# A change to a kernel

A Trainium2 kernel in raw Bass. Each change is traced through the code before it is run; then its result is given, and at the end why.

## The inputs

From the reference program:

~~~python
kernel_name = 'mk_flamingo_gated_d1_seqx_r8_055a3b'
~~~

The reference program's inputs, by name, type and shape:

~~~text
x: float32 [4, 256, 256]
ctx_2048: float32 [4, 256, 256]
g_xattn: float32 [1]
g_ffn: float32 [1]
L0_xattn_ln_w: float32 [256]
L0_xattn_ln_b: float32 [256]
L0_xattn_wq: float32 [2048, 256]
L0_xattn_wq_scale: float32 []
L0_xattn_q_in_scale: float32 [256]
L0_xattn_wqx: float32 [2048, 256]
L0_xattn_wqx_scale: float32 []
L0_xattn_qx_in_scale: float32 [256]
L0_xattn_wk: float32 [1024, 256]
L0_xattn_wk_scale: float32 []
L0_xattn_k_in_scale: float32 [256]
L0_xattn_wv: float32 [1024, 256]
L0_xattn_wv_scale: float32 []
L0_xattn_v_in_scale: float32 [256]
L0_xattn_w_kv_x: float32 [2048, 256]
L0_xattn_qln_w: float32 [128]
L0_xattn_qln_b: float32 [128]
L0_xattn_kln_w: float32 [128]
L0_xattn_kln_b: float32 [128]
L0_xattn_qxln_w: float32 [128]
L0_xattn_qxln_b: float32 [128]
L0_xattn_kxln_w: float32 [128]
L0_xattn_kxln_b: float32 [128]
L0_xattn_wproj: float32 [256, 4096]
L0_xattn_proj_w_scale: float32 []
L0_xattn_proj_in_scale: float32 []
L0_xattn_proj_smooth: float32 [4096]
L0_ffn_w_gate: float32 [256, 8]
L0_ffn_w1: float32 [8, 256, 512]
L0_ffn_w3: float32 [8, 256, 512]
L0_ffn_w2: float32 [8, 512, 256]
~~~

## The kernel

This version passes the check below. Parts that the changes do not touch are left out, as marked.

~~~python
from collections import namedtuple
from contextlib import ExitStack
import concourse.bass as bass
from concourse import mybir
P = 128
F32, F32R = mybir.dt.float32, mybir.dt.float32r
BF16, F16, I16 = mybir.dt.bfloat16, mybir.dt.float16, mybir.dt.int16
ALU = mybir.AluOpType
ACT = mybir.ActivationFunctionType
AX = mybir.AxisListType.X
EPS = 1e-5
FP8_MAX = 448.0
GRID = 2.0 ** -8
CLIP = FP8_MAX * GRID
ROUND7 = 1.5 * 2.0 ** 23 * 2.0 ** 7
ROWS = 1.5 * 2.0 ** 23 * P
C_LNW, C_LNB, C_INS, C_HLN, C_SMOOTH, C_SCAL = 0, 2, 4, 12, 20, 52
N_COLS = 60
S_WQ, S_WQX, S_WK, S_WV, S_PROJ, S_PIN, S_GX, S_GF = range(8)
# ... lines 20 to 28 stand in the diff
    KT = H // P
    ST = S // P
    D = P
    G = 8
    BLK = 8 * D
    NC_C = 6
    HC = 2 * S
    es = ExitStack()
    with es:
        def sb(name, shape, dt=F32):
            return es.enter_context(nc.sbuf_tensor(name, shape, dt))
        def sem(name):
# ... lines 41 to 46 stand in the diff
        stat6 = sb("stat6", [P, NT, 6])
        mv = sb("mv", [P, NT, 2])
        lnr = sb("lnr", [P, NT])
        ln_mr = sb("ln_mr", [P, NT])
        in_scale = sb("in_scale", [P, 8])
# ... lines 52 to 60 stand in the diff
        x1_mv = sb("x1_mv", [P, NT, 2])
        x1_rstd = sb("x1_rstd", [P, NT])
# ... lines 63 to 71 stand in the diff
        rstd = sb("rstd", [P, ST, 8])
        shared = sb("shared", [P, 2 * 2 * S + 3 * HC])
        qk = shared[:, 2 * 2 * S:]
        ctx_raw = shared[:, 0:KT * T].rearrange("p (k t) -> p k t", k=KT)
        qk_hi = sb("qk_hi", [P, 2, 3 * HC], F32R)
        qk_lo = sb("qk_lo", [P, 2, 3 * HC], F32R)
        v_hi = sb("v_hi", [P, B, ST, 2 * D], F32R)
        v_lo = sb("v_lo", [P, B, ST, 2 * D], F32R)
        nmax = sb("nmax", [P, 2, 2])
        psumm = sb("psumm", [P, 2, 2])
        rsum = sb("rsum", [P, 2, 2])
        probs = shared[:, 0:2 * 2 * S].rearrange("p (s t) -> p s t", s=2)
        pt_hi = sb("pt_hi", [P, ST * 2, S], F32R)
        pt_lo = sb("pt_lo", [P, ST * 2, S], F32R)
        y_bf = sb("y_bf", [P, 2, 2 * S], BF16)
        y16 = sb("y16", [P, 2, 2 * S], F16)
        cq = sb("cq", [P, 2, 2, 2 * S], F32R)
        gate = sb("gate", [P, 4])
        pj_a, pj_b = bank("pj_a"), bank("pj_b")
        s_bank = [bank("s_0"), bank("s_1")]
        t_bank = [bank("t_0"), route.bank]
        o_bank, acc_bank = bank("o_bank"), bank("acc_bank")
        cols_loaded = sem("cols_loaded")
        x_loaded = [sem(f"x_loaded_{c}") for c in range(3)]
# ... lines 96 to 106 left out
        pj_done, stats_ready, var_eps, rstd_ready, normq_done, normkv_done = (
            sem("pj_done"), sem("stats_ready"), sem("var_eps"), sem("rstd_ready"),
# ... lines 109 to 117 left out
        out_done, acc_read = sem("out_done"), sem("acc_read")
# ... lines 119 to 126 left out
        U = B * G
        pt_bank, hd_bank = t_bank
        E = route.gate_w.shape[2]
        T_LANE, T_BEFORE = firsts[0], firsts[-1]
        xnT = [start[:, b * KT * S:(b + 1) * KT * S].rearrange("p (k t) -> p k t", k=KT) for b in range(B)]
# ... lines 132 to 134 left out
        def input_tile(n):
            c = min(n // 8, 2)
            i, w = n - 8 * c, (chunks[c][1] - chunks[c][0]) * P
            typ, k = (i // KT, i % KT) if c < 2 else (i % 4, i // 4)
            if c < 2:
                return c, typ * KT + k, t_bank[c][:, k * w:(k + 1) * w], homes[c].bitcast(BF16)[:, i * w:(i + 1) * w]
            return c, typ * KT + k, t_bank[k][:], (y_bf, y16)[i % 2][:, i // 2 % 2, :].bitcast(BF16)
        def input_part(m):
            c = min(m // 4, 2)
            t = slice(chunks[c][0] * P, chunks[c][1] * P)
            if c < 2:
                h = homes[c][:, m % 4 * HC // 2:(m % 4 + 1) * HC // 2]
                return 2 * m + 2, h.bitcast(BF16), h.bitcast(F16), xq[:, m % 4, :, t]
            i = m - 8
            h = (y_bf, y16)[i % 2][:, i // 2 % 2, :]
            return 17 + i, h.bitcast(BF16), h.bitcast(F16), xq[:, i % 4, i // 4:i // 4 + 1, t]
        def above(value, least):
            return not isinstance(value, int) or value > least
        def below(unit):
            return not isinstance(unit, int) or unit < U
# ... lines 155 to 157 left out
        block = es.enter_context(nc.Block())
        def steps(step):
            for u in range(1, U):
                step(u // B, u // B % 2, u % B)
        @block.sync
        def _(sp):
# ... lines 164 to 166 left out
            def load_w(g):
                for blk, src, at, n in ((0, wq_v, g * 2 * D, 2), (2, wq_v, g * 2 * D + 2 * G * D, 2),
                                        (4, wq_v, g * D + 4 * G * D, 1), (7, wq_v, g * D + 5 * G * D, 1),
                                        (5, wkv_v, g * D, 1), (6, wkv_v, g * D + G * D, 1)):
                    sp.dma_start(w_raw[:, :, blk * D:(blk + n) * D],
                                 src[:, :, bass.ds(at, n * D)]).then_inc(w_loaded, 16)
            def load_wp(g):
                for a in range(2):
                    sp.dma_start(wp_raw[:, 2 * a:2 * a + 2, :],
                                 wp_v[:, bass.ds(g * 2 + a * 2 * G, 2), :]).then_inc(wp_loaded, 16)
            def load_x(c):
                t = slice(*chunks[c])
                sp.dma_start(acc[:, t], x.rearrange("b (s p) h -> p (b s) h", p=P)[:, t]).then_inc(x_loaded[c], 16)
            def load_ctx(c):
                t = slice(chunks[c][0] * P, chunks[c][1] * P)
                sp.dma_start(ctx_raw[:, :, t], ctxT.rearrange("(k p) t -> p k t", p=P)[:, :, t]).then_inc(ctx_loaded[c], 16)
            load_x(0)
            sp.dma_start(col[:], cols).then_inc(cols_loaded, 16)
            sp.dma_start(ident[:], eye).then_inc(cols_loaded, 16)
            load_x(1)
            load_w(0)
            load_ctx(0)
            load_ctx(1)
            load_x(2)
            load_ctx(2)
            load_wp(0)
            with sp.Fori(1, G) as g:
                sp.wait_ge(w_ready, g)
                sp.sem_inc(sync_gate, 1)
                load_w(g)
                sp.wait_ge(wp_ready, g)
                sp.sem_inc(sync_gate, 1)
                load_wp(g)
            sp.dma_start(route.gate_w[:], w_gate.rearrange("(k p) e -> p k e", p=P)).then_inc(route.gw_loaded, 16)
# ... lines 201 to 212 stand in the diff
                n = 2 * v + st if free is None else free
                t0 = (b * ST + st) * P
                if above(n, 0):
                    pe.wait_ge(normq_done, n)
                for typ, c0 in ((0, 0), (1, 2 * D)):
                    for i, (k, part) in enumerate(((0, 0), (0, 1), (1, 0), (1, 1))):
                        m = pe.matmul(to[:, c0:c0 + 2 * D], xq[:, typ, k, t0:t0 + P],
                                      w_ring[:, par, part, k, c0:c0 + 2 * D], start=i == 0, stop=i == 3)
                m.then_inc(pj_done, 1)
            def project_kv(v, par, b, st, to=pj_b, free=None):
                n = 2 * v + st if free is None else free
                t0 = (b * ST + st) * P
                if above(n, 0):
                    pe.wait_ge(normkv_done, n)
                for typ, c0, o0 in ((2, 4 * D, 0), (3, 7 * D, 3 * D)):
                    for i, (k, part) in enumerate(((0, 0), (0, 1), (1, 0), (1, 1))):
                        pe.matmul(to[:, o0:o0 + D], xq[:, typ, k, t0:t0 + P],
                                  w_ring[:, par, part, k, c0:c0 + D], start=i == 0, stop=i == 3)
                trio = [(k, c, part) for k in range(KT) for c, part in ((ctx_hi, 0), (ctx_hi, 1), (ctx_lo, 0))]
                for i, (k, c, part) in enumerate(trio):
                    m = pe.matmul(to[:, D:3 * D], c[:, k, t0:t0 + P], w_ring[:, par, part, k, 5 * D:7 * D],
                                  start=i == 0, stop=i == len(trio) - 1)
                m.then_inc(pj_done, 1)
            def scores(u, b, a, st):
# ... lines 237 to 245 left out
                for h in range(2):
                    qc = a * HC + h * S + st * P
                    for i, (l, r) in enumerate(((qk_hi, qk_hi), (qk_hi, qk_lo), (qk_lo, qk_hi))):
# ... lines 249 to 251 left out
            def turn_probs(u, a, st):
# ... lines 253 to 256 left out
                for kt in range(ST):
                    for h in range(2):
                        c = (kt * 2 + h) * P
                        m = pe.transpose(pt_bank[:, c:c + P], probs[:, st, h * S + kt * P:h * S + (kt + 1) * P], ident[:])
                m.then_inc(pt_done, 1)
            def turn_heads(u, b, i, to=hd_bank):
# ... lines 263 to 266 left out
                for j, blk in enumerate(((0, 1), (4, 5), (2, 3))[i]):
                    for st in range(ST):
                        c = (j * ST + st) * P
                        m = pe.transpose(to[:, c:c + P], qn[:, b % 2, st, blk * D:(blk + 1) * D], ident[:])
                m.then_inc(tq_done, 1)
            def values(u, b, a):
# ... lines 273 to 277 left out
                for i, (kt, l, r) in enumerate(trio):
# ... lines 279 to 282 left out
            def out_project(g, par, b, u, st):
# ... lines 284 to 290 left out
                for a in range(2):
                    for h in range(2):
                        for part in range(2):
                            m = pe.matmul(acc_bank[:, st * H:(st + 1) * H],
                                          cq[:, b % 2, a, h * S + st * P:h * S + (st + 1) * P],
                                          wp_ring[:, par, part, 2 * a + h, :], start=n == 0, stop=n == 7)
                            n += 1
                if st == ST - 1:
                    m.then_inc(out_done, 1)
            def turn_input(c):
# ... lines 301 to 303 left out
                for k in range(KT):
                    for j, t in enumerate(range(*chunks[c])):
                        to = t_bank[c][:, (k * 2 + j) * P:(k * 2 + j + 1) * P] if c < 2 else t_bank[k][:, j * P:(j + 1) * P]
                        m = pe.transpose(to, acc[:, t, k * P:(k + 1) * P], ident[:])
# ... lines 308 to 386 left out
            turn_probs(U - 1, 1, 0)
            out_project(G - 1, 1, B - 2, U - 2, 1)
            turn_probs(U - 1, 1, 1)
            values(U - 1, B - 1, 1)
            def turn_hat(b):
# ... lines 392 to 395 left out
                for k in range(KT):
                    for st in range(ST):
                        c = (k * ST + st) * P
                        m = pe.transpose(to[:, c:c + P], acc[:, b * ST + st, k * P:(k + 1) * P], ident[:])
                m.then_inc(xnt_turned, 1)
            def logits(b):
                pe.wait_ge(xnt_ready, b + 1)
                for st in range(ST):
                    t = b * ST + st
                    for k in range(KT):
                        m = pe.matmul(route.bank[:, t * E:(t + 1) * E], xnT[b][:, k, st * P:(st + 1) * P], route.gate_w[:, k, :],
                                      start=k == 0, stop=k == KT - 1)
# ... lines 408 to 416 left out
            for st in range(ST):
                out_project(G - 1, 1, B - 1, U - 1, st)
            turn_hat(2)
            pe.wait_ge(aff_done, 3 * U)
            pe.wait_ge(route.gw_loaded, 32)
# ... lines 422 to 425 left out
            pe.wait_ge(route.tables_cast, 3)
# ... lines 427 to 434 left out
            pe.matmul(route.bank[:, 2 * NT * E:(2 * NT + 1) * E], route.ones[:], route.bias[:],
                      start=False, stop=True).then_inc(route.ranked, 1)
        @block.scalar
        def _(act):
            def square_q(v, st, src=pj_a):
                act.wait_ge(pj_done, 2 * (2 * v + st) + 1)
# ... lines 441 to 443 left out
            def square_kv(v, b, st, src=pj_b):
                act.wait_ge(pj_done, 2 * (2 * v + st) + 2)
# ... lines 446 to 450 left out
                act.copy(v_hi[:, b, st, :], src[:, 2 * D:4 * D]).then_inc(stats_ready, 1)
# ... lines 452 to 460 left out
            def probs_hi(u, a, st):
                act.wait_ge(pt_done, 4 * u + 2 * a + st + 1)
                act.copy(pt_hi[:, :, st * P:(st + 1) * P],
                         pt_bank[:].rearrange("p (n s) -> p n s", n=4)).then_inc(pthi_done, 1)
            def affine(u, i, src=hd_bank):
                act.wait_ge(tq_done, 3 * u + i + 1)
                at = (0, 2 * HC, HC)[i]
                for w, c0, n in (((0, 0, HC),), ((2, 0, S), (3, S, S)), ((1, 0, HC),))[i]:
                    m = act.activation(qk[:, at + c0:at + c0 + n], src[:, c0:c0 + n], ACT.Identity,
                                       scale=head_w[:, 2 * w:2 * w + 1], bias=head_w[:, 2 * w + 1:2 * w + 2])
                m.then_inc(aff_done, 1)
            def smooth(g, u, a):
                n = 2 * u + a
                act.wait_ge(pv_done, n + 1)
                if not isinstance(n, int):
                    act.sem_inc(act_gate, 1)
                if above(n, 1):
                    act.wait_ge(clip_done, n - 1)
                    if not isinstance(n, int):
                        act.sem_inc(act_gate, 1)
                for h in range(2):
                    m = act.activation(y_bf[:, a, h * S:(h + 1) * S], o_bank[:, h * S:(h + 1) * S], ACT.Copy,
                                       scale=inv_smooth[:, bass.ds(g * 2 + a * 16 + h, 1)])
                m.then_inc(o_read, 1)
            def weights_hi(g, par, c):
# ... lines 486 to 489 left out
                if c == 0 and g > 1:
                    act.wait_ge(pj_done, 16 * (g - 1))
                k, c0 = c // 2, (c % 2) * BLK // 2
                act.copy(w_ring[:, par, 0, k, c0:c0 + BLK // 2], w_raw[:, k, c0:c0 + BLK // 2]).then_inc(w_hi_done, 1)
            act.wait_ge(cols_loaded, 32)
            act.activation(gate[:, 0:1], col[:, C_SCAL + S_GX:C_SCAL + S_GX + 1], ACT.Tanh).then_inc(gated, 1)
            act.activation(route.fgate[:], col[:, C_SCAL + S_GF:C_SCAL + S_GF + 1], ACT.Tanh).then_inc(route.f_gated, 1)
# ... lines 497 to 503 left out
            def split_ctx(c):
                act.wait_ge(ctx_loaded[c], 16)
                t = slice(chunks[c][0] * P, chunks[c][1] * P)
                act.copy(ctx_hi[:, :, t], ctx_raw[:, :, t]).then_inc(ctx_hi_done, 1)
# ... lines 508 to 529 left out
            for t in range(*chunks[2]):
                m = act.activation(acc[:, t, :], acc[:, t, :], ACT.Identity, scale=lnr[:, t:t + 1], bias=ln_mr[:, t:t + 1])
# ... lines 532 to 594 left out
            act.wait_ge(route.gw_loaded, 32)
            act.copy(route.before[:], route.table[:, T_BEFORE:T_BEFORE + P]).then_inc(route.tables_cast, 1)
            probs_hi(U - 1, 1, 0)
            probs_hi(U - 1, 1, 1)
            smooth(G - 1, U - 1, 1)
            def hat_copy(b):
                act.wait_ge(xnt_turned, b + 1)
                act.copy(xnT[b].rearrange("p k t -> p (k t)"), (pj_a, pj_b)[b % 2][:]).then_inc(xnt_ready, 1)
# ... lines 603 to 613 left out
        def _(dve):
# ... lines 615 to 659 left out
            def accumulate(u, b):
                dve.wait_ge(out_done, u + 1)
                a = acc[:, b * ST:(b + 1) * ST, :].rearrange("p s h -> p (s h)")
# ... lines 663 to 666 left out
            def x1_tiles(b):
# ... lines 668 to 670 left out
                dve.wait_ge(acc_read, U - B + b + 1)
                for t in tiles:
                    dve.scalar_tensor_tensor(x1[:, t, :], acc[:, t, :], attn_gate[:, 0:1], x1[:, t, :],
# ... lines 674 to 680 left out
            def x1_normalise(b):
                dve.wait_ge(x1_rstd_ready, b + 1)
                for t in range(b * ST, (b + 1) * ST):
                    dve.tensor_scalar(acc[:, t, :], x1[:, t, :], x1_mv[:, t, 0:1], x1_rstd[:, t:t + 1],
                                      ALU.subtract, ALU.mult).then_inc(row_norm, 1)
            def sum_weights(g, k):
# ... lines 687 to 689 left out
                dve.wait_ge(w_summed, KT * g + (1 - k if g == 0 else k) + 1)
                dve.tensor_scalar(w_mean[:, k], w_sum[:, k], -1.0 / D, None, ALU.mult).then_inc(w_meaned, 1)
            def centre_weights(g, k, blocks):
                dve.wait_ge(w_meaned, KT * g + (1 - k if g == 0 else k) + 1)
# ... lines 694 to 701 left out
            def weights_lo(g, par, c):
                dve.wait_ge(w_hi_done, 4 * g + ((c + 2) % 4 if g == 0 else c) + 1)
                k, c0 = c // 2, (c % 2) * BLK // 2
                m = dve.tensor_tensor(w_ring[:, par, 1, k, c0:c0 + BLK // 2], w_raw[:, k, c0:c0 + BLK // 2],
                                      w_ring[:, par, 0, k, c0:c0 + BLK // 2].bitcast(F32), ALU.subtract)
                if c == (1 if g == 0 else 3):
                    m.then_inc(w_ready, 1)
            def row_stats(c):
                tiles = range(*chunks[c])
                dve.wait_ge(x_loaded[c], 16)
                for t in tiles:
                    dve.bn_stats(stat6[:, t, :], acc[:, t, :]).then_inc(ln_chain, 1)
# ... lines 714 to 717 left out
            def row_normalise(c):
                dve.wait_ge(ln_rstd, c + 1)
                for t in range(*chunks[c]):
                    m = dve.tensor_scalar(acc[:, t, :], acc[:, t, :], mv[:, t, 0:1], lnr[:, t:t + 1], ALU.subtract, ALU.mult)
                m.then_inc(z_ready, 1)
            def clip_in(m):
                tiles, y, to, _ = input_part(m)
# ... lines 725 to 736 left out
            def ctx_rest(c):
                dve.wait_ge(ctx_hi_done, c + 1)
                t = slice(chunks[c][0] * P, chunks[c][1] * P)
                dve.tensor_tensor(ctx_lo[:, :, t], ctx_raw[:, :, t], ctx_hi[:, :, t].bitcast(F32),
                                  ALU.subtract).then_inc(ctx_split, 1)
            dve.memset(route.ones[:], 1.0).then_inc(route.tables_cast, 1)
            dve.memset(route.bias[:], (P - 1) / 2.0 / P).then_inc(route.tables_cast, 1)
# ... lines 744 to 754 left out
            for i in range(4):
                v = inv_in[:, i * KT:(i + 1) * KT]
                dve.scalar_tensor_tensor(in_scale[:, i * KT:(i + 1) * KT], v, GRID, col[:, C_LNW:C_LNW + KT], ALU.mult, ALU.mult)
                m = dve.scalar_tensor_tensor(in_shift[:, i * KT:(i + 1) * KT], v, GRID, col[:, C_LNB:C_LNB + KT],
# ... lines 759 to 763 left out
            for i, blks in enumerate(((0, 1), (2, 3), (4,), (7,))):
                for n in blks:
                    m = dve.tensor_tensor(w_scale[:, :, n], col[:, C_INS + i * KT:C_INS + (i + 1) * KT],
                                          col[:, C_SCAL + i:C_SCAL + i + 1].broadcast_to([P, KT]), ALU.mult)
# ... lines 768 to 807 left out
            for k in range(KT):
# ... lines 809 to 827 left out
            def step(g, par, b):
# ... lines 829 to 869 left out
                if above(u, 1):
                    accumulate(u - 2, (b - 2) % B)
                    if isinstance(u, int) and u - 2 >= U - B:
# ... lines 873 to 907 left out
            probs_lo(U - 1, 1, 0)
            quantise(U - 1, 0)
            accumulate(U - 2, B - 2)
            probs_lo(U - 1, 1, 1)
            x1_normalise(B - 3)
            x1_tiles(B - 2)
            quantise(U - 1, 1)
            x1_normalise(B - 2)
            accumulate(U - 1, B - 1)
            x1_tiles(B - 1)
            x1_normalise(B - 1)
            dve.wait_ge(route.gw_loaded, 32)
# ... lines 920 to 922 left out
            dve.tensor_tensor(route.gap[:, :, E:E + TOP], route.top[:, :, 0:TOP],
                              route.top[:, :, 0:1].broadcast_to([P, NT, TOP]), ALU.subtract).then_inc(route.gap_ready, 1)
        @block.gpsimd
        def _(pool):
            def wait(s, value):
                pool.wait_ge(s, value)
                if not isinstance(value, int):
                    pool.sem_inc(pool_gate, 1)
# ... lines 931 to 947 left out
            def widen(u, b, a):
                wait(grid_done, 2 * u + a + 1)
                if above(u, 1):
                    wait(out_done, u - 1)
# ... lines 952 to 959 left out
            def wp_hi(g, par, a):
                if a == 0:
                    wait(wp_loaded, 32 * (g + 1))
                    if above(g, 1):
                        wait(out_done, 4 * (g - 1))
                n = slice(2 * a, 2 * a + 2)
                pool.tensor_scalar(wp_ring[:, par, 0, n], wp_raw[:, n], 1.0, 1.0, ALU.mult, ALU.mult).then_inc(wp_hi_done, 1)
            def wp_lo(g, par, a):
                wait(wp_hi_done, 2 * g + a + 1)
                n = slice(2 * a, 2 * a + 2)
                m = pool.tensor_tensor(wp_ring[:, par, 1, n], wp_raw[:, n], wp_ring[:, par, 0, n].bitcast(F32),
# ... lines 971 to 993 left out
            def widen_in(m):
                _, _, y, to = input_part(m)
                pool.wait_ge(xq_grid, m + 1)
                pool.tensor_scalar(to, y.rearrange("p (k t) -> p k t", k=to.shape[1]), 1.0 / GRID, 1.0,
# ... lines 998 to 1031 left out
            def step(g, par, b):
# ... lines 1033 to 1042 left out
                        wp_hi(g + 1, 1 - par, b - 2)
                if isinstance(u, int) and u == U - 1:
                    x1_power(0)
                if below(u + 1):
                    heads_hi(u + 1, bh, 0)
                if above(u, 0):
                    scale_probs(u, 0, 0)
                if below(u + 2):
                    power(u + 2, 0)
                if above(u, 0):
                    scale_probs(u, 0, 1)
                if above(u, 0):
                    widen(u - 1, b1, 1)
                scale_probs(u, 1, 0)
                if below(u + 2):
                    power(u + 2, 1)
                if prep:
                    if b >= 2:
                        wp_lo(g + 1, 1 - par, b - 2)
            steps(step)
            scale_probs(U - 1, 1, 1)
            widen(U - 1, B - 1, 0)
            x1_power(B - 3)
            x1_power(B - 2)
# ... lines 1067 to 1076 stand in the diff
            return es.enter_context(nc.sbuf_tensor(name, shape, dt))
        def sem(name):
# ... lines 1079 to 1089 stand in the diff
        end_row = sb("end_row", [P, E])
        first_row = sb("first_row", [P, E])
        passed = sb("passed", [P, SLOTS, E])
        slot_f = sb("slot_f", [P, SLOTS])
        slot_expert = sb("slot_expert", [P, SLOTS], mybir.dt.int32)
        row = sb("row", [P, NT, E])
        row_pick = sb("row_pick", [P, TOP, NT, E])
        row_f = sb("row_f", [P, TOP, NT])
        prob = sb("prob", [P, NT, E + TOP])
        row_slot = sb("row_slot", [P, TOP * NT])
        row_place = sb("row_place", [P, TOP * NT])
        at_place = sb("at_place", [P, TOP * NT, P], BF16)
        at_slot = sb("at_slot", [P, TOP * NT, SLOTS], BF16)
        id_slot = sb("id_slot", [P, 2, TOP * NT, SLOTS], BF16)
        slot_token = sb("slot_token", [P, SLOTS], mybir.dt.uint32)
        factor = sb("factor", [P, TOP, NT])
        left = sb("left", [P, 2, TOP * NT])
        factor_part = sb("factor_part", [P, 3, TOP * NT], BF16)
        off_place = sb("off_place", [P, TOP * NT])
        scale_slot = sb("scale_slot", [P, 3, TOP * NT, SLOTS], BF16)
        row_scale = sb("row_scale", [P, SLOTS])
        silu_first = sb("silu_first", [P, 1])
        chosen = route.chosen
        last_start = sb("last_start", [P, E])
        late = sb("late", [P, E])
        in_last = sb("in_last", [P, E], BF16)
        over = sb("over", [P, E])
        fill_place = sb("fill_place", [P, E])
        fill_off = sb("fill_off", [P, E])
        fill_at_slot = sb("fill_at_slot", [P, E, SLOTS], BF16)
        fill_id = sb("fill_id", [P, 2, E, SLOTS], BF16)
        fill_at_place = sb("fill_at_place", [P, E, P], BF16)
        row_out = sb("row_out", [P, SLOTS])
        wrap = sb("wrap", [P, SLOTS])
        slot_out = sb("slot_out", [P, SLOTS], mybir.dt.uint32)
        xs = sb("xs", [P, 2, H])
        xsT_hi = sb("xsT_hi", [P, 2, KT, P], F32R)
        xsT_lo = sb("xsT_lo", [P, 2, KT, P], F32R)
        act_h = sb("act_h", [P, 2, I])
        hid = sb("hid", [P, 2, I])
        hidT = sb("hidT", [P, 2, I])
        y_sb = sb("y_sb", [P, 2, H])
        h1_bank = [bank("h1_0"), bank("h1_1")]
# ... lines 1133 to 1139 stand in the diff
        placed, tokens_found, tokens_known = sem("placed"), sem("tokens_found"), sem("tokens_known")
        xt_done, xt_ready, xt_split = sem("xt_done"), sem("xt_ready"), sem("xt_split")
        w_high, w_split = sem("w_high"), sem("w_split")
        h_done, silu_done, hid_ready, ht_done, ht_ready, y_done, y_copied = (
            sem("h_done"), sem("silu_done"), sem("hid_ready"), sem("ht_done"), sem("ht_ready"), sem("y_done"), sem("y_copied"))
        scattered = sem("scattered")
# ... lines 1146 to 1152 stand in the diff
        def steps(eng, step):
            for n in range(3):
                step(n, n % 2)
            with eng.Fori(0, (SLOTS - 7) // 2) as pair:
                step(2 * pair + 3, 1)
                step(2 * pair + 4, 0)
            for n in range(SLOTS - 4, SLOTS):
                step(n, n % 2)
        def least(value, n):
            return not isinstance(value, int) or value >= n
        def loads(n, par):
# ... lines 1164 to 1178 stand in the diff
            def turn_rows(n, par):
                pe.wait_ge(slot_loaded[par], loads(n, par))
                if least(n, 1):
                    pe.wait_ge(xt_split, n)
                for k in range(KT):
                    m = pe.transpose(xt_bank[:, k * P:(k + 1) * P], xs[:, par, k * P:(k + 1) * P], ident[:])
                m.then_inc(xt_done, 1)
            def hidden(n, par, i):
                if i == 0:
                    pe.wait_ge(xt_split, n + 1)
                    if least(n, 2):
                        pe.wait_ge(hid_ready, n - 1)
                bk = (h1_bank, h3_bank)[i]
                pe.wait_ge(w_split, 2 * n + i + 1)
                trio = [(k, l, r) for k in range(KT) for l, r in ((xsT_hi, w13_hi), (xsT_hi, w13_lo), (xsT_lo, w13_hi))]
                for j, (k, l, r) in enumerate(trio):
                    m = pe.matmul(bk[par][:], l[:, par, k, :], r[:, par, i, k * I:(k + 1) * I],
                                  start=j == 0, stop=j == len(trio) - 1)
                m.then_inc(h_done, 1)
            def turn_hidden(n, par):
                pe.wait_ge(hid_ready, n + 1)
                if least(n, 1):
                    pe.wait_ge(ht_ready, n)
                for j in range(IT):
                    m = pe.transpose(ht_bank[:, j * P:(j + 1) * P], hid[:, par, j * P:(j + 1) * P], ident[:])
                m.then_inc(ht_done, 1)
            def down(n, par):
                e = pe.value_load(slot_expert[0:1, bass.ds(n, 1)], min_val=0, max_val=E - 1)
# ... lines 1207 to 1209 left out
                for j in range(IT):
                    m = pe.matmul(y_bank[par][:, 0:H], hidT[:, par, j * P:(j + 1) * P],
                                  w2_sb[:, bass.ds(e, 1), j, :].rearrange("p e i -> p (e i)"), start=j == 0, stop=j == IT - 1)
# ... lines 1213 to 1246 left out
                    pe.wait_ge(scales_known, 1)
                    pe.wait_ge(tokens_known, 1)
                if not isinstance(n, int) or n + 2 < SLOTS:
                    turn_rows(n + 2, par)
                more = not isinstance(n, int) or n + 1 < SLOTS
                if more:
                    hidden(n + 1, 1 - par, 0)
                if least(n, 1):
                    down(n - 1, 1 - par)
                if more:
                    hidden(n + 1, 1 - par, 1)
                turn_hidden(n, par)
            steps(pe, step)
            down(SLOTS - 1, 0)
        @block.scalar
        def _(act):
            act.wait_ge(route.gap_ready, 1)
            act.activation(prob[:], gap[:], ACT.Exp, scale=CAP).then_inc(exped, 1)
            act.activation(silu_first[:], table[:, 0:1], ACT.Silu)
            def rows_turned(n, par):
                act.wait_ge(xt_done, n + 1)
                if least(n, 2):
                    act.wait_ge(h_done, 2 * (n - 2) + 2)
# ... lines 1270 to 1282 stand in the diff
            rows_turned(1, 1)
            def step(n, par):
                act.wait_ge(h_done, 2 * n + 1)
                if least(n, 2):
                    act.wait_ge(hid_ready, n - 1)
                act.activation(act_h[:, par, :], h1_bank[par][:], ACT.Silu).then_inc(silu_done, 1)
                if not isinstance(n, int) or n + 2 < SLOTS:
                    rows_turned(n + 2, par)
                    weights_high(n + 2, par)
                act.wait_ge(ht_done, n + 1)
                if least(n, 2):
                    act.wait_ge(y_done, n - 1)
                act.copy(hidT[:, par, :], ht_bank[:]).then_inc(ht_ready, 1)
            steps(act, step)
        @block.vector
        def _(dve):
            chain = [0]
            def link(m):
                chain[0] += 1
                m.then_inc(routed, 1)
                dve.wait_ge(routed, chain[0])
            def over_e(v, n=NT):
                return v.rearrange("p (t o) -> p t o", o=1).broadcast_to([P, n, E])
            def over_rows(v, n=NT):
# ... lines 1307 to 1309 left out
            dve.wait_ge(ranked, 1)
# ... lines 1311 to 1319 left out
            rows = row_f[:].rearrange("p j t -> p (j t)")
            link(dve.tensor_scalar(row_slot[:], rows, ROWS, ROWS, ALU.add, ALU.subtract))
            dve.tensor_tensor(at_slot[:], table[:, T_SLOT:T_SLOT + SLOTS].rearrange("p (o s) -> p o s", o=1)
                              .broadcast_to([P, TOP * NT, SLOTS]), over_slots(row_slot[:]), ALU.is_equal).then_inc(sloted, 1)
            link(dve.tensor_tensor(row_place[:], rows, row_slot[:], ALU.subtract))
# ... lines 1325 to 1339 left out
            dve.wait_ge(exped, 1)
            dve.wait_ge(route.f_gated, 1)
            link(dve.tensor_reduce(total[:], prob[:, :, 0:E], AX, ALU.add))
            link(dve.reciprocal(total[:], total[:]))
            link(dve.tensor_scalar(total[:], total[:], route.fgate[:, 0:1], None, ALU.mult))
            link(dve.tensor_tensor(factor[:], prob[:, :, E:E + TOP].rearrange("p t j -> p j t"),
                                   total[:].rearrange("p (o t) -> p o t", o=1).broadcast_to([P, TOP, NT]), ALU.mult))
            whole = factor[:].rearrange("p j t -> p (j t)")
            link(dve.tensor_copy(factor_part[:, 0, :], whole))
            link(dve.tensor_tensor(left[:, 0, :], whole, factor_part[:, 0, :], ALU.subtract))
            link(dve.tensor_copy(factor_part[:, 1, :], left[:, 0, :]))
            link(dve.tensor_tensor(left[:, 1, :], left[:, 0, :], factor_part[:, 1, :], ALU.subtract))
            link(dve.tensor_copy(factor_part[:, 2, :], left[:, 1, :]))
            for part in range(3):
                m = dve.tensor_tensor(scale_slot[:, part], at_slot[:], over_slots(factor_part[:, part, :]), ALU.mult)
            m.then_inc(weighed, 1)
            def rows_rest(n, par):
                dve.wait_ge(xt_ready, n + 1)
                if least(n, 2):
                    dve.wait_ge(h_done, 2 * (n - 2) + 2)
                dve.tensor_tensor(xsT_lo[:, par].rearrange("p k c -> p (k c)"), xt_bank[:, 0:KT * P],
                                  xsT_hi[:, par].rearrange("p k c -> p (k c)"), ALU.subtract).then_inc(xt_split, 1)
            def expert_of(n):
                return dve.value_load(slot_expert[0:1, bass.ds(n, 1)], min_val=0, max_val=E - 1)
            def weights_rest(n, par, e, i):
# ... lines 1365 to 1371 stand in the diff
                link(dve.tensor_scalar(last_start[:], end_row[:], -float(P), None, ALU.add))
                dve.tensor_tensor(over[:], y_bank[0][:, 2 * NT * E:2 * NT * E + E], rows_of[:], ALU.subtract)
                dve.tensor_tensor(fill_at_slot[:], table[:, T_SLOT:T_SLOT + SLOTS].rearrange("p (o s) -> p o s", o=1).broadcast_to([P, E, SLOTS]),
                                  last_start[:].rearrange("p (e o) -> p e o", o=1).broadcast_to([P, E, SLOTS]), ALU.is_equal)
                link(dve.scalar_tensor_tensor(late[:], last_start[:], -(P - 1) / 2.0, tokens[1], ALU.add, ALU.is_le))
                dve.tensor_tensor(in_last[:], late[:], tokens[0], ALU.mult).then_inc(last_known, 1)
            def fill_places():
                dve.wait_ge(last_known, 1)
                dve.wait_ge(last_ranked, 1)
                link(dve.scalar_tensor_tensor(fill_place[:], y_bank[1][:, SLOTS:SLOTS + E], -1.0, over[:], ALU.mult, ALU.add))
                link(dve.scalar_tensor_tensor(fill_place[:], in_last[:], float(NT * P), fill_place[:], ALU.mult, ALU.add))
                link(dve.tensor_scalar(fill_place[:], fill_place[:], table[:, T_ROW:T_ROW + 1], (P + 1) / 2.0, ALU.add, ALU.add))
                link(dve.tensor_scalar(fill_off[:], fill_place[:], -1.0, table[:, T_ROW:T_ROW + 1], ALU.mult, ALU.add))
                for part, v in enumerate((table[:, T_TILE:T_TILE + E], fill_off[:])):
                    dve.tensor_tensor(fill_id[:, part], fill_at_slot[:], v.rearrange("p (e o) -> p e o", o=1).broadcast_to([P, E, SLOTS]),
                                      ALU.mult)
            def fill_table():
                for e in range(0, E, QUARTER):
                    m = dve.tensor_tensor(fill_at_place[:, e:e + QUARTER, :],
                                          table[:, T_PLACE:T_PLACE + P].rearrange("p (o r) -> p o r", o=1).broadcast_to([P, QUARTER, P]),
                                          fill_place[:, e:e + QUARTER].rearrange("p (e o) -> p e o", o=1).broadcast_to([P, QUARTER, P]),
                                          ALU.is_equal)
                m.then_inc(fill_known, 1)
            def out_rows_known():
# ... lines 1396 to 1399 left out
            def take_y(n, par):
# ... lines 1401 to 1403 left out
                dve.tensor_scalar(y_sb[:, par, :], y_bank[par][:, 0:H], row_scale[:, bass.ds(n, 1)], None,
# ... lines 1405 to 1439 left out
        def _(pool):
# ... lines 1441 to 1446 left out
            pool.wait_ge(route.hat_stored, 32)
            pool.wait_ge(tokens_known, 1)
            def load(n, par):
                if n >= 2:
                    pool.wait_ge(xt_done, n - 1)
                pool.indirect_dma_start(xs[:, par, :], None, x_hat,
                                        bass.IndirectOffsetOnAxis(ap=slot_token[:, n:n + 1], axis=0)).then_inc(slot_loaded[par], 16)
            out_rows = out.rearrange("b s h -> (b s) h")
            def scatter(n, par):
# ... lines 1456 to 1458 left out
                pool.indirect_dma_start(out_rows, bass.IndirectOffsetOnAxis(ap=slot_out[:, n:n + 1], axis=0),
# ... lines 1460 to 1462 left out
            pool.wait_ge(route.sums_begun, 16)
# ... lines 1464 to 1468 left out
                    scatter(n - 1, (n - 1) % 2)
            scatter(SLOTS - 1, (SLOTS - 1) % 2)
def slot_count(tokens, experts):
    return (2 * tokens + experts * (P - 1)) // P
def block_kernel(nc, x, ctxT, wT, wkvT, wpT, cols, eye, w_gate, w1, w3, w2, tables, out):
    B, S, H = x.shape
    slots = slot_count(B * S, w1.shape[0])
    x_hat = nc.dram_tensor("x_hat", [B * S + P, H], F32).ap()
    T, E = B * S // P, w1.shape[0]
    firsts = table_columns(E, slots, TOP * T)
    es = ExitStack()
    with es:
        def sb(name, shape, dt=F32):
            return es.enter_context(nc.sbuf_tensor(name, shape, dt))
        acc = sb("acc", [P, T, H])
        attn_gate = sb("attn_gate", [P, 1])
        ident = sb("ident", [P, P])
        col = sb("col", [P, N_COLS])
        half = sb("half", [P, 8])
        spare = sb("spare", [P, T * H])
        row_norm = es.enter_context(nc.semaphore("row_norm"))
        route = Route(
            no_row=sb("no_row", [P, 1, H]), gate_w=sb("gate_w", [P, H // P, E]), table=sb("table", [P, tables.shape[1]]), ones=sb("ones", [P, P], BF16),
            before=sb("before", [P, P], BF16), bias=sb("bias", [P, E], BF16), cap=sb("cap", [P, T, E]), top=sb("top", [P, T, 8]),
# ... lines 1493 to 1503 stand in the diff
        firsts.append(at)
        at += width
    return firsts
def tables(np, tokens, experts):
    middle = np.arange(P) - (P - 1) / 2.0
    earlier = np.tril(np.ones((experts, experts), np.float32), -1)
    flat = [np.arange(experts), earlier.ravel(), np.arange(slot_count(tokens, experts)) * P,
            np.tile(np.arange(0, tokens, P), 2) - tokens, middle]
    same = np.tile(np.concatenate(flat).astype(np.float32), (P, 1))
    return np.concatenate([same, middle.astype(np.float32)[:, None], np.triu(np.ones((P, P), np.float32), 1)], axis=1)
def kernel(**inputs):
    import numpy as np
    import concourse.bacc as bacc
    from concourse.bass_utils import run_bass_kernel_spmd
    i = {k: np.asarray(v) for k, v in inputs.items()}
    a = {k.removeprefix("L0_xattn_"): v for k, v in i.items()}
    def per_tile(v):
        return v.reshape(-1, P).T
    def spread(v):
        return np.broadcast_to(v.reshape(1, 1), (P, 1))
    cols = np.concatenate(
        [per_tile(a[n]) for n in ("ln_w", "ln_b", "q_in_scale", "qx_in_scale", "k_in_scale", "v_in_scale",
                                  "qln_w", "qln_b", "qxln_w", "qxln_b", "kln_w", "kln_b", "kxln_w", "kxln_b",
                                  "proj_smooth")]
        + [spread(a[n]) for n in ("wq_scale", "wqx_scale", "wk_scale", "wv_scale", "proj_w_scale", "proj_in_scale",
                                  "g_xattn", "g_ffn")], axis=1)
    arrays = {
        "x": i["x"],
        "ctxT": i["ctx_2048"].reshape(-1, i["x"].shape[-1]).T,
        "wT": np.concatenate([a[n].T for n in ("wq", "wqx", "wk", "wv")], axis=1),
        "wkvT": a["w_kv_x"].T,
        "wpT": a["wproj"].T,
# ... lines 1536 to 1538 left out
        "w1": i["L0_ffn_w1"],
        "w3": i["L0_ffn_w3"],
        "w2": i["L0_ffn_w2"],
        "tables": tables(np, i["x"].shape[0] * i["x"].shape[1], i["L0_ffn_w1"].shape[0]),
# ... lines 1543 to 1545 left out
    args = [nc.dram_tensor(k, v.shape, mybir.dt.from_np(v.dtype), kind="ExternalInput").ap() for k, v in arrays.items()]
    out = nc.dram_tensor("out", i["x"].shape, F32, kind="ExternalOutput").ap()
# ... lines 1548 to 1550 left out
~~~

## The check

Each version is built for the chip and then run in the instruction-level simulator with its race detector on. The run must end, and the outputs must be finite and agree with the reference within bounds. A version can fail by a data race, a semaphore race, a deadlock, NaN or inf, wrong values, a read of memory that it has not written, or a refusal by the build. The simulator fills memory that was never written with NaN and refuses most reads of bytes that still belong to an earlier tile.

## Change 1, to the kernel above

~~~diff
--- before.py
+++ after.py
@@ -20,9 +20,9 @@
 CAP = 30.0
 TOP = 2
 Route = namedtuple("Route", "gate_w table ones before bias cap top top_i top_f pick chosen gap fgate bank "
-                            "no_row row_cleared gw_loaded hat_stored sums_begun tables_cast f_gated gap_ready ranked")
+                            "no_row row_cleared e_loaded gw_loaded hat_stored sums_begun tables_cast f_gated gap_ready ranked")
 def attention(nc, x, ctxT, wT, wkvT, wpT, cols, eye, w_gate, tables, firsts, acc, attn_gate, ident, col, half, spare, row_norm,
-              route, x_hat, out):
+              route, x_hat, out, expert_w, w1, w3, w2):
     B, S, H = x.shape
     T = B * S
     NT = T // P
@@ -41,6 +41,12 @@
             return es.enter_context(nc.semaphore(name))
         def bank(name):
             return es.enter_context(nc.psum_tensor(name, [P, 512], F32))
+        w_ring = sb("w_ring", [P, 2, 2, KT, BLK], F32R)
+        xq = sb("xq", [P, 4, KT, T], F32R)
+        ctx_hi = sb("ctx_hi", [P, KT, T], F32R)
+        ctx_lo = sb("ctx_lo", [P, KT, T], F32R)
+        wp_raw = sb("wp_raw", [P, 4, H])
+        wp_ring = sb("wp_ring", [P, 2, 2, 4, H], F32R)
         inv_in = sb("inv_in", [P, 8])
         inv_smooth = sb("inv_smooth", [P, 32])
         head_w = sb("head_w", [P, 8])
@@ -52,9 +58,6 @@
         in_shift = sb("in_shift", [P, 8])
         QN = 2 * ST * NC_C * D
         start = sb("start", [P, QN + NC_C * D // 2])
-        xq = sb("xq", [P, 4, KT, T], F32R)
-        ctx_hi = sb("ctx_hi", [P, KT, T], F32R)
-        ctx_lo = sb("ctx_lo", [P, KT, T], F32R)
         w_raw = spare[:].rearrange("p (k c) -> p k c", k=KT)
         x1 = spare[:].rearrange("p (t h) -> p t h", t=NT)
         x1_stat6 = sb("x1_stat6", [P, NT, 6])
@@ -63,9 +66,6 @@
         w_sum = sb("w_sum", [P, KT, NC_C])
         w_scale = sb("w_scale", [P, KT, 8])
         w_mean = sb("w_mean", [P, KT, NC_C])
-        w_ring = sb("w_ring", [P, 2, 2, KT, BLK], F32R)
-        wp_raw = sb("wp_raw", [P, 4, H])
-        wp_ring = sb("wp_ring", [P, 2, 2, 4, H], F32R)
         qn = start[:, 0:QN].rearrange("p (u s c) -> p u s c", u=2, s=ST)
         sq_junk = start[:, QN:].bitcast(BF16).rearrange("p (n d) -> p n d", d=D)
         ssq = sb("ssq", [P, ST, 8])
@@ -201,12 +201,24 @@
             sp.dma_start(route.table[:], tables).then_inc(route.gw_loaded, 16)
             sp.wait_ge(w_ready, G)
             sp.dma_start(x1, x.rearrange("b (s p) h -> p (b s) h", p=P)).then_inc(x_reloaded, 16)
+            def load_expert(e):
+                n = KT * w1.shape[2]
+                at = expert_w[:, 3 * e * n:3 * (e + 1) * n]
+                for i, w in enumerate((w1, w3, w2)):
+                    rows = w.shape[1] // P
+                    sp.dma_start(at[:, i * n:(i + 1) * n].rearrange("p (k c) -> p k c", k=rows),
+                                 w[e].rearrange("(k p) c -> p k c", p=P)).then_inc(route.e_loaded, 16)
+            sp.wait_ge(pj_done, 4 * U)
+            for e in range(E - 1):
+                load_expert(e)
             sp.wait_ge(row_norm, NT)
             hat_rows = x_hat.rearrange("(t p) h -> p t h", p=P)
             sp.dma_start(hat_rows[:, 0:NT], acc[:]).then_inc(route.hat_stored, 16)
             sp.wait_ge(route.row_cleared, 1)
             sp.dma_start(hat_rows[:, NT:NT + 1], route.no_row[:]).then_inc(route.hat_stored, 16)
             sp.dma_start(out.rearrange("b (s p) h -> p (b s) h", p=P), x1).then_inc(route.sums_begun, 16)
+            sp.wait_ge(out_done, U)
+            load_expert(E - 1)
         @block.tensor
         def _(pe):
             def project_q(v, par, b, st, to=pj_a, free=None):
@@ -1067,10 +1079,12 @@
             widen(U - 1, B - 1, 1)
             x1_power(B - 1)
             pool.memset(route.no_row[:], 0.0).then_inc(route.row_cleared, 1)
-def experts(nc, w1, w3, w2, firsts, out, acc, ident, route, x_hat, SLOTS):
+def experts(nc, expert_w, firsts, out, acc, ident, route, x_hat, SLOTS, inner):
     NT, H = acc.shape[1:]
-    E, _, I = w1.shape
-    KT, IT = H // P, I // P
+    E = route.gate_w.shape[2]
+    KT = H // P
+    I = inner
+    IT = I // P
     es = ExitStack()
     with es:
         def sb(name, shape, dt=F32):
@@ -1079,11 +1093,13 @@
             return es.enter_context(nc.semaphore(name))
         def bank(name):
             return es.enter_context(nc.psum_tensor(name, [P, 512], F32))
+        sb("expert_home", expert_w.shape)
         table, top, pick, gap = route.table, route.top, route.pick, route.gap
-        w13_sb = sb("w13_sb", [P, E, 2, KT, I])
+        by_expert = expert_w[:, 0:E * 3 * KT * I].rearrange("p (e n) -> p e n", e=E)
+        w13_sb = by_expert[:, :, 0:2 * KT * I].rearrange("p e (i n) -> p e i n", i=2)
+        w2_sb = by_expert[:, :, 2 * KT * I:3 * KT * I].rearrange("p e (j h) -> p e j h", j=IT)
         w13_hi = sb("w13_hi", [P, 2, 2, KT * I], F32R)
         w13_lo = sb("w13_lo", [P, 2, 2, KT * I], F32R)
-        w2_sb = sb("w2_sb", [P, E, IT, H])
         total = sb("total", [P, NT])
         rows_of = sb("rows_of", [P, E])
         pairs = sb("pairs", [P, E, E])
@@ -1133,7 +1149,7 @@
         h3_bank = [bank("h3_0"), bank("h3_1")]
         ht_bank, xt_bank = bank("ht_bank"), bank("xt_bank")
         y_bank = [route.bank, bank("y_1")]
-        e_loaded, routed, exped, ranked = sem("e_loaded"), sem("routed"), sem("exped"), route.ranked
+        routed, exped, ranked = sem("routed"), sem("exped"), route.ranked
         sloted, pool_placed = sem("sloted"), sem("pool_placed")
         slots_known = sem("slots_known")
         slot_loaded = [sem("slot_loaded_0"), sem("slot_loaded_1")]
@@ -1146,7 +1162,6 @@
         last_known, last_ranked, fill_known, fill_found, out_known = (
             sem("last_known"), sem("last_ranked"), sem("fill_known"), sem("fill_found"), sem("out_known"))
         weighed, scales_found, scales_known = sem("weighed"), sem("scales_found"), sem("scales_known")
-        expert_gate = sem("expert_gate")
         T_LANE, T_BEFORE8, T_SLOT, T_TILE, T_PLACE, T_ROW, T_BEFORE = firsts
         block = es.enter_context(nc.Block())
         QUARTER = TOP * NT // 4
@@ -1164,15 +1179,6 @@
             return 8 * (n - par) + 16
         @block.sync
         def _(sp):
-            with sp.Fori(0, E) as e:
-                sp.dma_start(w13_sb[:, bass.ds(e, 1), 0].rearrange("p e k i -> p (e k) i"),
-                             w1[bass.ds(e, 1)].rearrange("e (k p) i -> p (e k) i", p=P)).then_inc(e_loaded, 16)
-                sp.dma_start(w13_sb[:, bass.ds(e, 1), 1].rearrange("p e k i -> p (e k) i"),
-                             w3[bass.ds(e, 1)].rearrange("e (k p) i -> p (e k) i", p=P)).then_inc(e_loaded, 16)
-                sp.dma_start(w2_sb[:, bass.ds(e, 1)].rearrange("p e k i -> p (e k) i"),
-                             w2[bass.ds(e, 1)].rearrange("e (k p) i -> p (e k) i", p=P)).then_inc(e_loaded, 16)
-                sp.wait_ge(e_loaded, 48 * (e + 1))
-                sp.sem_inc(expert_gate, 1)
             sp.wait_ge(scattered, 16 * SLOTS)
         @block.tensor
         def _(pe):
@@ -1270,13 +1276,13 @@
                 act.copy(xsT_hi[:, par].rearrange("p k c -> p (k c)"), xt_bank[:, 0:KT * P]).then_inc(xt_ready, 1)
             def weights_high(n, par):
                 e = act.value_load(slot_expert[0:1, bass.ds(n, 1)], min_val=0, max_val=E - 1)
-                act.wait_ge(e_loaded, 48 * (e + 1))
                 for i in range(2):
                     if least(n, 2):
                         act.wait_ge(h_done, 2 * (n - 2) + i + 1)
                         act.wait_ge(w_split, 2 * (n - 2) + i + 1)
-                    act.copy(w13_hi[:, par, i, :], w13_sb[:, bass.ds(e, 1), i].rearrange("p e k i -> p (e k i)")).then_inc(w_high, 1)
+                    act.copy(w13_hi[:, par, i, :], w13_sb[:, bass.ds(e, 1), i].rearrange("p e n -> p (e n)")).then_inc(w_high, 1)
             act.wait_ge(slots_known, 1)
+            act.wait_ge(route.e_loaded, 48 * E)
             weights_high(0, 0)
             rows_turned(0, 0)
             weights_high(1, 1)
@@ -1365,7 +1371,7 @@
                 dve.wait_ge(w_high, 2 * n + i + 1)
                 if least(n, 2):
                     dve.wait_ge(h_done, 2 * (n - 2) + i + 1)
-                dve.tensor_tensor(w13_lo[:, par, i, :], w13_sb[:, bass.ds(e, 1), i].rearrange("p e k i -> p (e k i)"),
+                dve.tensor_tensor(w13_lo[:, par, i, :], w13_sb[:, bass.ds(e, 1), i].rearrange("p e n -> p (e n)"),
                                   w13_hi[:, par, i, :], ALU.subtract).then_inc(w_split, 1)
             def last_rows():
                 tokens = [v[:].rearrange("p t e -> p (t e)")[:, 0:E * E:E + 1] for v in (chosen, row)]
@@ -1493,11 +1499,14 @@
             top_i=sb("top_i", [P, T, 8], mybir.dt.uint32), top_f=sb("top_f", [P, T, TOP]), pick=sb("pick", [P, TOP, T, E]),
             chosen=sb("chosen", [P, T, E], BF16), gap=sb("gap", [P, T, E + TOP]), fgate=sb("fgate", [P, 1]),
             bank=es.enter_context(nc.psum_tensor("route_bank", [P, 512], F32)),
-            **{n: es.enter_context(nc.semaphore(n)) for n in ("row_cleared", "gw_loaded", "hat_stored", "sums_begun", "tables_cast", "f_gated",
+            **{n: es.enter_context(nc.semaphore(n)) for n in ("row_cleared", "e_loaded", "gw_loaded", "hat_stored", "sums_begun", "tables_cast", "f_gated",
                                                               "gap_ready", "ranked")})
+        home = [P, E * 3 * (H // P) * w1.shape[2]]
+        with nc.sbuf_tensor("expert_w", home, F32) as expert_w:
+            pass
         attention(nc, x, ctxT, wT, wkvT, wpT, cols, eye, w_gate, tables, firsts, acc, attn_gate, ident, col, half, spare, row_norm,
-                  route, x_hat, out)
-        experts(nc, w1, w3, w2, firsts, out, acc, ident, route, x_hat, slots)
+                  route, x_hat, out, expert_w, w1, w3, w2)
+        experts(nc, expert_w, firsts, out, acc, ident, route, x_hat, slots, w1.shape[2])
 def table_columns(experts, slots, rows):
     at, firsts = 0, []
     for width in (experts, experts * experts, slots, rows, P, 1, P):
~~~

### Trace

1. Hunks in order.
   - `Route` gains `e_loaded`, and `attention` gains `expert_w, w1, w3, w2`.
   - `w_ring, xq, ctx_hi, ctx_lo, wp_raw, wp_ring` become the first six SBUF allocations of `attention`; their old lines go.
   - The sync queue gains `load_expert`, waits on `pj_done` and `out_done`, and 24 DMAs.
   - `experts` takes `expert_w` and `inner`, allocates `expert_home`, and makes `w13_sb` and `w2_sb` views. Its own `e_loaded`, `expert_gate` and load loop go.
   - `weights_high` loses its wait per expert; the scalar queue waits once for `48 * E`. Two rearranges become `"p e n -> p (e n)"`.
   - `block_kernel` opens and closes `expert_w`, and passes it on.

2. Shapes. `C_LNW, C_LNB = 0, 2` gives KT = 2, H = 256. `pt_bank` viewed as n=4 blocks of 128 gives ST = 2, S = 256. `act.wait_ge(pj_done, 16 * (g - 1))` at four increments a unit gives B = 4, so T = 1024, NT = 8, U = 32. `act.copy(hidT[:, par, :], ht_bank[:])` gives I = 512, IT = 4. The diagonal `0:E * E:E + 1` over NT*E columns, together with QUARTER = 4, fits E = 8, and SLOTS is then 3064 // 128 = 23.

3. Where does `expert_w` lie? It holds 8*3*2*512 = 24576 floats, 98304 bytes per partition, opened after every outer tensor and closed at once. The next SBUF allocation is `w_ring`, the first `sb` call in `attention`; after that stack unwinds, the next is `expert_home`, the first in `experts`. With context-managed allocation that frees on exit, all three start at one address. `expert_home` keeps later tensors of `experts` off the weights. It replaces 65536 + 32768 bytes by 98304, so space does not grow.

4. What does each expert overwrite?
   - `w_ring`: 2*2*2*1024*4 = 32768, ending at 32768.
   - `xq`: 4*2*1024*4 = 32768, ending at 65536.
   - `ctx_hi` and `ctx_lo`: 8192 each, ending at 81920.
   - `wp_raw`: 4*256*4 = 4096, ending at 86016.
   - `wp_ring`: 2*2*4*256*4 = 16384, ending at 102400.

   One expert is 3072 floats, 12288 bytes. Experts 0 to 6 end at 7*12288 = 86016, exactly the end of `wp_raw`. Expert 7 covers 86016 to 98304, inside `wp_ring`. No buffer behind `wp_ring` is touched.

5. Is `sp.wait_ge(pj_done, 4 * U)` late enough for the projection operands? `project_q` and `project_kv` each increment once per (unit, st): 4 a unit, 128 in all. The last is `project_kv` of unit 31, st 1, as `square_kv` expects with 2*(2*31+1)+2 = 128. So 128 cannot be met early or exceeded. The printed readers of `xq`, `ctx_hi` and `ctx_lo` at that stage are these matmuls. The Trainium skill's TensorE page says matmuls complete in program order, so all earlier reads have ended. The scalar and vector writes of `w_ring` and `ctx` precede the projections that consume them.

6. `wp_raw` is not read by the tensor engine, so does 128 cover it? Its last readers are `wp_hi` and `wp_lo` for g = 7, on the Pool queue in steps u = 26 and 27 (b = 2, 3). The last `project_kv` waits `normkv_done` for n = 2*31+1 = 63, meaning st 0 of unit 31 has been normalised. That normalisation uses `rstd`, produced by `power(u + 2, 0)` at Pool step u = 29, behind `wp_lo(7, 1, 1)` of step 27 in the queue. Each Pool core handles instructions in order, and a completion joins all eight cores, so the later completion covers the earlier reads. The body of `power` and the wait in the normalisation are left out; the names `rstd_ready` and `normkv_done` and the data dependence carry this link.

7. Does expert 7 meet a live `wp_ring`? Its DMA follows `sp.wait_ge(out_done, U)`. `out_project` increments once per unit at st == 1, 32 in total, the last from the tail loop for U-1. Every read of `wp_ring` by the tensor engine is then over. The Pool writes for g = 7 came before those matmuls.

8. Can the sync queue stall the rest? Ahead of the new wait it has issued every weight, the gate table and the `x1` reload, so nothing that leads to the last projection needs a later sync instruction. `row_norm` and the hat store are needed only after projections. `out_done` at 32 is already implied by the eight `row_norm` increments, since batch 3 accumulates on `out_done`. No cycle appears.

9. Count of `e_loaded`: 3 DMAs * 16 * 8 = 384, and the wait is 48*8 = 384. Does sharing one semaphore break the DMA warning about partial counts? Only a value short of the total would be ambiguous; here the total is awaited, so all 24 have landed. The semaphore is outer, so it survives the end of `attention`.

10. Layout. For e = 0, w1 goes to columns 0:1024 as k=2, c=512; w3 to 1024:2048; w2 with rows = 4 to 2048:3072 as k=4, c=256. The views take 0:2048 split by i=2 and 2048:3072 split by j=4. For e = 3 the base is 9216, and for e = 7 it is 21504, both equal to e*3072 in `by_expert`. All 24576 columns are written. `"p e n -> p (e n)"` merges an e of size one, so stride does not matter. Each destination stays inside its row, partitions in dim 0, as the DMA page of the Trainium skill demands.

11. Readers after the removed per-expert waits. The scalar copies follow the 384 wait in their queue. `weights_rest` waits `w_high`, incremented by those copies. `down` reads `w2_sb`; its waits (lines 1207 to 1209) are left out, but it needs `hidT`, whose `ht_ready` is raised by scalar copies after the same wait. `expert_gate` had no printed waiter outside the removed loop. `E` is defined in `attention` before the sync block; `I` and `IT` are redefined in `experts`. dtypes remain F32.

12. Weighing. No fault is found. The riskiest new access is the load of expert 6 over `wp_raw`, closed by `pe.wait_ge(normkv_done, n)` ahead of the last `pj_done`, through the Pool queue order. Two smaller doubts remain: using `expert_w` after its context has closed, on which the Trainium skill does not say, and late users hidden in omitted lines. The byte boundaries match the two waits exactly, so the forecast is a pass; a data race would be the likeliest alternative.

Verdict before the run: it passes the check (chance of passing: 82 in 100).

### Result

The version passed the check.

## Why change 1 passed

A near version read memory that it had not written, or went out of bounds:

~~~text
RuntimeError: Attempt to read data for sbuf tensor expert_w (id: 26) accessed memory that's potentially conflicting with
  - w13_hi (line 1091, 
~~~

From that version to this one:

~~~diff
--- before.py
+++ after.py
@@ -1094,4 +1094,5 @@
         def bank(name):
             return es.enter_context(nc.psum_tensor(name, [P, 512], F32))
+        sb("expert_home", expert_w.shape)
         table, top, pick, gap = route.table, route.top, route.pick, route.gap
         by_expert = expert_w[:, 0:E * 3 * KT * I].rearrange("p (e n) -> p e n", e=E)
@@ -1100,5 +1101,4 @@
         w13_hi = sb("w13_hi", [P, 2, 2, KT * I], F32R)
         w13_lo = sb("w13_lo", [P, 2, 2, KT * I], F32R)
-        sb("expert_home", expert_w.shape)
         total = sb("total", [P, NT])
         rows_of = sb("rows_of", [P, E])
~~~

`block_kernel` opens `expert_w` and closes it at once, so its bytes are free again while `attention` and `experts` still use the handle. `experts` reads the weights through `by_expert`, so none of its own tensors may be placed on them. The place that could break most easily is the order of its `sb` calls. `sb("expert_home", expert_w.shape)` is the first, so it takes the address that `expert_w` had and reserves all 98304 bytes (shapes as inferred from the printed uses) before `w13_hi`.

In the near version the same line stood after `w13_hi` and `w13_lo`. `w13_hi` was then the first allocation and came to lie on the first weights. The message names exactly that pair: a read of `expert_w` "potentially conflicting with" `w13_hi`; the rest of its list is cut off. The rule, from the message and the code, is that a tensor read after its scope has closed must not overlap a later allocation that writes the shared bytes between the tensor's own load and that read.

In `attention` the overlap is intended. The first `sb` calls lie under the weights, and the loads wait for `pj_done` at `4 * U` and, for the last expert, `out_done` at `U`. No version without those waits is shown here.

The trace in hindsight. The forecast was right. Step 3 decided it: it placed `expert_w`, `w_ring` and `expert_home` at one address and said that `expert_home` keeps later tensors off the weights, which the near version confirms. The recounted figures hold: 7 * 12288 = 86016, 4 * 32 = 128 and 48 * 8 = 384. Step 6 rested on left-out bodies of `power` and the normalisation, and step 11 on left-out waits in `down`. The pass settles the doubt about using the handle after its scope closed, and shows no race in the simulator for those two; it settles nothing about the chip.

To carry over. When a tensor's handle outlives its allocation scope, check that each scope opened between its first load and its last read reserves the same bytes before any other allocation, or writes nothing on them until that read, and that writes into it wait for the last reader and the last writer of every buffer beneath.
